# A change to a kernel

A Trainium2 kernel in raw Bass. Each change is traced through the code before it is run; then its result is given, and at the end why.

## The inputs

From the reference program:

~~~python
kernel_name = 'mk_flamingo_gated_d2_seqx_r8_11a623'
~~~

The reference program's inputs, by name, type and shape:

~~~text
x: float32 [16, 128, 128]
ctx_1024: float32 [16, 128, 128]
g_xattn: float32 [2]
g_ffn: float32 [2]
L0_xattn_Wq: float32 [128, 128]
L0_xattn_bq: float32 [128]
L0_xattn_Wk: float32 [128, 128]
L0_xattn_bk: float32 [128]
L0_xattn_Wv: float32 [128, 128]
L0_xattn_bv: float32 [128]
L0_xattn_Wo: float32 [128, 128]
L0_xattn_bo: float32 [128]
L0_ffn_router_w: float32 [128, 8]
L0_ffn_router_b: float32 [8]
L0_ffn_w1: float32 [8, 128, 1024]
L0_ffn_w2: float32 [8, 512, 128]
L1_xattn_w_q: float32 [128, 128]
L1_xattn_w_k: float32 [128, 128]
L1_xattn_w_v: float32 [128, 128]
L1_xattn_w_o: float32 [128, 128]
L1_ffn_W1: float32 [8, 128, 512]
L1_ffn_b1: float32 [8, 512]
L1_ffn_W2: float32 [8, 512, 128]
L1_ffn_b2: float32 [8, 128]
~~~

## The kernel

This version passes the check below. Parts that the changes do not touch are left out, as marked.

~~~python
import numpy as np
import concourse.bass as bass
from concourse import mybir
from contextlib import ExitStack
STOP = "end"
class Chain:
    def __init__(self, eng, sem):
        self.eng, self.sem, self.base, self.k, self.inside = eng, sem, 0, 0, None
    def link(self, ins):
        ins.then_inc(self.sem, 1)
        self.k += 1
        self.eng.wait_ge(self.sem, self.base + self.k)
    def enter(self, i, per):
        self.inside = (self.base + self.k, per)
        self.base, self.k = self.base + self.k + i * per, 0
    def leave(self, turns):
        start, per = self.inside
        assert self.k == per, (self.k, per)
        self.base, self.k, self.inside = start + per * turns, 0, None
class Lin:
    def __init__(self, j, a, b):
        self.j, self.a, self.b = j, a if j is not None else 0, b
    def __add__(self, n):
        return Lin(self.j, self.a, self.b + n)
    def __sub__(self, n):
        return self + -n
    def __mul__(self, n):
        return Lin(self.j, self.a * n, self.b * n)
    def value(self):
        return self.b if self.j is None else self.j * self.a + self.b
def wait(eng, sem, count):
    if isinstance(count, Lin):
        if count.b <= 0:
            assert count.j is None
            return
        count = count.value()
    elif count <= 0:
        return
    eng.wait_ge(sem, count)
FFN = (512, 512)
def build(nc, A, out):
    f32, bf16, i32 = mybir.dt.float32, mybir.dt.bfloat16, mybir.dt.int32
    ALU, ACT, AX = mybir.AluOpType, mybir.ActivationFunctionType, mybir.AxisListType.X
    ds = bass.ds
    NB, T, D = A["x"].shape
    H, HD = 16, 8
    NE = A["rw"].shape[1]
# ... lines 48 to 50 left out
    G, GB = 4, NB // 4
    GT = GB * T
    NTOK = NB * T
    K = NTOK // T + NE - 1
    KP = K + 1
    R = 4
    EPS = 1e-5
    NEWTON = 3
    ROUND = 1.5 * 2.0 ** 23
    PARTS = 3
    SK = PARTS * PARTS * HD
    HU = H // 2
    NU = 2 * NB
    VW = 32
    WARM = (26, 22, 30, 14, 44, 12, 4)
    ctx = ExitStack()
    def sb(name, shape, dt=f32):
        return ctx.enter_context(nc.sbuf_tensor(name, shape, dt))
    def sem(name):
        return ctx.enter_context(nc.semaphore(name))
    def bc(ap, at, n):
        shape = list(ap.shape)
        return ap.unsqueeze(at).broadcast_to(shape[:at] + [n] + shape[at:])
    def scratch(name, shape, dt=f32):
        return nc.dram_tensor(name, shape, dt, kind="Internal").ap()
    with ctx:
# ... lines 77 to 82 left out
        bank = [ctx.enter_context(nc.psum_tensor(f"bank{i}", [128, 512], f32)) for i in range(4)]
        pairA = ctx.enter_context(nc.psum_tensor("pairA", [128, 2, 512], f32))
        pairB = ctx.enter_context(nc.psum_tensor("pairB", [128, 2, 512], f32))
# ... lines 86 to 90 left out
        before = sb("before", [128, 128], bf16)
# ... lines 92 to 101 left out
        tg = sb("tg", [128, 4])
# ... lines 103 to 114 left out
        ctx_s = sb("ctx_s", [128, NB, D])
        big = sb("big", [128, NB, 128])
        ctxT = sb("ctxT", [128, NTOK])
        vals = sb("vals", [128, NB, D])
        vpad = sb("vpad", [128, 2, H, VW])
        qs = sb("qs", [SK, 2, H, 2 * T], bf16)
        ks = sb("ks", [SK, 2, H, 2 * T], bf16)
        prob = sb("prob", [128, 2, HU, T])
        negm = sb("negm", [128, 2, HU])
        mparts = sb("mparts", [128, 2, PARTS, HU], bf16)
        mrow = sb("mrow", [PARTS * HU, 2, T], bf16)
        osb = sb("osb", [128, 512])
        rl = sb("rl", [128, H])
        an = sb("an", [128, D])
        anT = sb("anT", [128, T])
# ... lines 130 to 142 left out
        parts = sb("parts", [128, G, PARTS, GT], bf16)
        res = sb("res", [128, 2, GT])
# ... lines 145 to 150 left out
        r16 = sb("r16", [128, 8, NB])
# ... lines 152 to 156 left out
        maxp = sb("maxp", [128, NB])
# ... lines 158 to 168 left out
        S = {}
        def s(name):
            if name not in S:
                S[name] = sem("s_" + name)
            return S[name]
        PE, DV, AC, SP, PO = [], [], [], [], []
        ch = {}
        def chain(eng, name):
            if name not in ch:
                ch[name] = Chain(eng, s("chain_" + name))
            return ch[name]
        MEAN, RSTD, NMR = (lnv[:, k, :] for k in (6, 3, 7))
        def stats(eng, b):
            return eng.bn_stats(st[:, b, :].rearrange("p a d -> p (a d)"), x[:, b, :].rearrange("p a d -> p (a d)"))
        def rstd(tag, last):
            def dve(eng):
                c = chain(eng, "dve")
                last(eng, c)
# ... lines 187 to 205 left out
        def normalise(tag, who):
            def dve(eng, b):
                return eng.tensor_scalar(xn[:, b, :], x[:, b, :], MEAN[:, b:b + 1], RSTD[:, b:b + 1], ALU.subtract, ALU.mult)
            def act(eng, b):
                return eng.activation(xn[:, b, :], x[:, b, :], ACT.Identity, bias=NMR[:, b:b + 1], scale=RSTD[:, b:b + 1])
# ... lines 211 to 216 left out
                def run(eng, mine=mine, name=name, one=one):
                    eng.wait_ge(s("rstd"), "abcd".index(tag) + 1)
                    for g in range(G):
                        for j in mine:
                            i = one(eng, g * GB + j)
                        i.then_inc(s(f"xn{name}"), 1)
                queue.append(run)
            def ready(eng, g):
                for name in sorted(set(who)):
                    eng.wait_ge(s(f"xn{name}"), before_[name] + g + 1)
            return ready
        def warm(eng, bank_, n):
            for _ in range(n):
                eng.matmul(bank_, onesb[:, :], fill_b[:, :], start=True, stop=True)
        def load_x(eng, g):
            eng.dma_start(x[:, g * GB:(g + 1) * GB, :], A["x"][g * GB:(g + 1) * GB].rearrange("b t d -> t b d")).then_inc(s(f"x_in{g}"), 16)
# ... lines 233 to 249 left out
        def loads_act(eng):
            for g in range(G // 2, G):
                load_x(eng, g)
            eng.dma_start(gates[:, :], A["gates"].broadcast_to((128, 4))).then_inc(s("gates"), 16)
            for g in range(G):
                eng.dma_start(ctx_s[:, g * GB:(g + 1) * GB, :], A["ctx"][g * GB:(g + 1) * GB].rearrange("b t d -> t b d")).then_inc(s(f"ctx{g}"), 16)
            eng.wait_ge(s("gates"), 16)
            eng.activation(tg[:, :], gates[:, :], ACT.Tanh).then_inc(s("tg"), 1)
        AC.append(loads_act)
        def consts(eng):
            eng.memset(onesb[:, :], 1.0)
            eng.memset(fill_b[:, :], 0.0).then_inc(s("fill"), 1)
            eng.memset(ident[:, :], 0.0).then_inc(s("c0"), 1)
            eng.wait_ge(s("c0"), 1)
            eng.affine_select(out=ident[:, :], in_=ident[:, :], compare_op=ALU.not_equal, fill=1.0,
                              base=0, pattern=[[-1, 128]], channel_multiplier=1).then_inc(s("ident"), 1)
            eng.memset(onehot_b[:, :, :], 0.0).then_inc(s("c0"), 1)
            eng.memset(onesf[:, :], 1.0)
            eng.memset(len_row[:, :], float(T))
            eng.wait_ge(s("c0"), 2)
            eng.affine_select(out=onehot_b[:, :, :], in_=onehot_b[:, :, :], compare_op=ALU.not_equal, fill=1.0,
                              base=0, pattern=[[1, NB], [-1, NB]], channel_multiplier=0).then_inc(s("onehot"), 1)
            eng.memset(before[:, :], 1.0)
            eng.memset(pick[:, :, :], 0.0)
            eng.iota(iota_e[:, :], pattern=[[1, NE]], base=0, channel_multiplier=0, allow_small_or_imprecise_dtypes=True)
# ... lines 275 to 284 left out
            for i in range(PARTS):
                eng.affine_select(out=pick[:, :, :], in_=pick[:, :, :], compare_op=ALU.not_equal, fill=1.0,
                                  base=-i * HU, pattern=[[-1, HU], [0, T]], channel_multiplier=1).then_inc(s("c0"), 1)
                eng.wait_ge(s("c0"), 4 + i)
            eng.tensor_copy(identb[:, :], ident[:, :])
            eng.memset(vpad[:, :, :, :], 0.0).then_inc(s("c0"), 1)
            eng.wait_ge(s("c0"), 4 + PARTS)
            eng.memset(vpad[:, :, :, HD:HD + 1], 1.0).then_inc(s("consts"), 1)
            eng.wait_ge(s("w1"), 16 * 9)
            eng.tensor_tensor(b2a[:, :], b2a[:, :], b2b[:, :], ALU.add).then_inc(s("b2pair"), 1)
# ... lines 295 to 298 left out
        def a_stats(eng, c):
            for b in range(NB):
                if b % GB == 0:
                    eng.wait_ge(s(f"x_in{b // GB}"), 16)
                i = stats(eng, slice(b, b + 1))
            c.link(i)
        rstd("a", a_stats)
        def a_weights(eng):
            eng.wait_ge(s("onehot"), 1)
            eng.tensor_tensor(ohr[:, :, :], onehot_b[:, :, :], bc(RSTD, 2, NB), ALU.mult).then_inc(s("ohr"), 1)
        DV.append(a_weights)
        def a_csum(eng):
            for g in range(G):
                eng.wait_ge(s("ctxT"), g + 1)
                i = eng.reduce_sum(sumsT[:, 1, g * GB:(g + 1) * GB], ctxT[:, g * GT:(g + 1) * GT].rearrange("p (b t) -> p b t", t=T), AX)
            i.then_inc(s("csum"), 1)
# ... lines 315 to 387 left out
        def a_pool(eng):
            eng.wait_ge(s("wvo"), 1)
            eng.wait_ge(s("xsum"), 1)
            eng.tensor_tensor(x[:, :, :], x[:, :, :], bc(bvo[:, :], 1, NB), ALU.add).then_inc(s("xb"), 1)
        PO.append(a_pool)
        def a_sp(eng):
            eng.wait_ge(s("band"), 1)
            eng.dma_start(band_d, band[:, :]).then_inc(s("band_d"), 16)
            eng.wait_ge(s("band_d"), 16)
            src = bass.AP(band_d.tensor, 0, [[1, T], [2 * T, NB], [1, T]])
            for g in range(G):
                eng.dma_start(big[:, g * GB:(g + 1) * GB, :], src[:, g * GB:(g + 1) * GB, :]).then_inc(s(f"C{g}"), 16)
        SP.append(a_sp)
        def k_act(eng):
            for g in range(G):
                eng.wait_ge(s("kr1"), g + 1)
                eng.activation(parts[:, g, 1, :], res[:, g % 2, :], ACT.Copy).then_inc(s("k2"), 1)
        AC.append(k_act)
        def k_dve(eng):
            def rest(g):
                eng.wait_ge(s("k2"), g + 1)
                eng.tensor_tensor(parts[:, g, 2, :], res[:, g % 2, :], parts[:, g, 1, :], ALU.subtract).then_inc(s("kp"), 1)
            for g in range(G):
                if g >= 2:
                    rest(g - 2)
                    eng.wait_ge(s("kp"), g - 1)
                eng.wait_ge(s("k1"), g + 1)
                eng.tensor_tensor(res[:, g % 2, :], bank[g], parts[:, g, 0, :], ALU.subtract).then_inc(s("kr1"), 1)
            rest(G - 2)
            rest(G - 1)
        DV.append(k_dve)
        def k_sp(eng):
            for g in range(G):
                eng.wait_ge(s("kp"), g + 1)
                for i in range(PARTS):
                    eng.dma_start(kstack_d[:, i, :, g * GT:(g + 1) * GT].rearrange("j p t -> p j t"), parts[:, g, :, :])\
                       .then_inc(s("kstack_d"), 16)
        SP.append(k_sp)
        def ctxmix_pe(eng):
            def mixed(g):
                eng.wait_ge(s("gt"), g + 1)
                if g >= 2:
                    eng.wait_ge(s("x1"), g - 1)
                for j in range(GB):
                    i = eng.matmul(bank[6 + g % 2][:, j * D:(j + 1) * D], gt[:, g % 2, j * T:(j + 1) * T], wvo[:, :], start=True, stop=True)
                i.then_inc(s("mix"), 1)
# ... lines 434 to 445 left out
        def ctxmix_act(eng):
            for g in range(G):
                eng.wait_ge(s("gtp"), g + 1)
                if g >= 2:
                    eng.wait_ge(s("mix"), g - 1)
                eng.activation(gt[:, g % 2, :], bank[4 + g % 2], ACT.Copy).then_inc(s("gt"), 1)
        AC.append(ctxmix_act)
        def ctxmix_dve(eng):
            eng.wait_ge(s("xb"), 1)
            for g in range(G):
                eng.wait_ge(s("mix"), g + 1)
                v = x[:, g * GB:(g + 1) * GB, :].rearrange("p b d -> p (b d)")
                eng.tensor_tensor(v, bank[6 + g % 2], v, ALU.add).then_inc(s("x1"), 1)
                eng.wait_ge(s("x1"), g + 1)
                for j in range(GB):
                    i = stats(eng, slice(g * GB + j, g * GB + j + 1))
            chain(eng, "dve").link(i)
        DV.append(ctxmix_dve)
        def finish(eng):
            eng.wait_ge(s("final"), 1)
            eng.dma_start(out.rearrange("b t d -> t b d"), x[:, :, :]).then_inc(s("out"), 16)
            eng.wait_ge(s("out"), 16)
        def done():
            def last(eng):
                eng.wait_ge(s("out"), 16)
            DV.append(lambda eng: chain(eng, "dve").link(eng.tensor_copy(lnv[:, 0, 0:1], ident[:, 0:1])))
            DV.append(lambda eng: eng.tensor_copy(lnv[:, 1, 0:1], ident[:, 0:1]).then_inc(s("final"), 1))
            SP.append(finish)
        def emit():
            with nc.Block() as block:
                for deco, steps in ((block.tensor, PE), (block.vector, DV), (block.scalar, AC), (block.sync, SP), (block.gpsimd, PO)):
                    def body(eng, steps=steps):
                        for f in steps:
                            f(eng)
                    deco(body)
# ... lines 481 to 486 left out
        def nearest(eng, c, dst, src):
            c.link(eng.tensor_scalar(dst, src, ROUND, None, ALU.add))
            c.link(eng.tensor_scalar(dst, dst, -ROUND, None, ALU.add))
        def values():
            def v_pe(eng):
                for g in range(G):
                    eng.wait_ge(s("xbT"), G)
                    if g >= 2:
                        eng.wait_ge(s("v"), g - 1)
                    for j in range(GB):
                        i = eng.matmul(bank[g % 2][:, j * 128:(j + 1) * 128], ctxT[:, g * GT + j * T:g * GT + (j + 1) * T], wv1[:, :],
                                       start=True, stop=True)
                    i.then_inc(s("vproj"), 1)
                eng.wait_ge(s("v"), G)
            PE.append(v_pe)
            def v_act(eng):
                for g in range(G):
                    eng.wait_ge(s("vproj"), g + 1)
                    eng.activation(vals[:, g * GB:(g + 1) * GB, :],
                                   bank[g % 2].rearrange("p (b d) -> p b d", b=GB), ACT.Copy).then_inc(s("v"), 1)
# ... lines 507 to 509 left out
            def pe(eng):
                eng.wait_ge(s("oh"), nth)
                eng.matmul(bank[3][:, 0:(NB + 1) * NE], before[:, :], ohb[:, :, :].rearrange("p b e -> p (b e)"), start=True, stop=False)
                for b in range(NB):
                    i = eng.matmul(bank[3][:, (b + 1) * NE:(NB + 1) * NE].rearrange("p (b e) -> p b e", e=NE), onesb[:, :],
                                   bc(ohb[:, b, :], 1, NB - b), start=False, stop=(b == NB - 1))
                i.then_inc(s("rank"), 1)
# ... lines 517 to 559 left out
            def pe2(eng):
                eng.wait_ge(s("hot"), nth)
                for b in range(NB):
                    i = eng.matmul(bank[4][:, 0:3 * KP], ohp[:, b, :], ohk[:, b, :, :].rearrange("p a k -> p (a k)"),
                                   start=(b == 0), stop=(b == NB - 1))
                i.then_inc(s("inv"), 1)
                warm(eng, bank[5], WARM[3])
            PE.append(pe2)
            def sp(eng):
                v = rows_d[tag].rearrange("(b t) d -> t b d", t=T)
                for g in range(G):
                    xn_ready(eng, g)
                    eng.dma_start(v[:, g * GB:(g + 1) * GB, :], xn[:, g * GB:(g + 1) * GB, :]).then_inc(s("rows_" + tag), 16)
            SP.append(sp)
        class Tile:
            def __init__(self, j, k):
                self.j, self.at = j, k
                self.k, self.r, self.turn = Lin(j, R, k), k % R, Lin(j, 1, k // R)
                self.first, self.last = (j is None and k == n for n in (0, K - 1))
                self.bank = k % 2
            def plus(self, d):
                return Tile(self.j, self.at + d)
        PEEL = R + 1
        TURNS = (K - PEEL) // R
        def tiles(step):
            def run(eng):
                for k in range(PEEL):
                    step(eng, Tile(None, k))
                with eng.Fori(0, TURNS) as j:
                    for k in range(PEEL, PEEL + R):
                        step(eng, Tile(j, k))
                for k in range(PEEL + TURNS * R, K):
                    step(eng, Tile(None, k))
            return run
# ... lines 594 to 597 left out
            def logits(g):
                eng.wait_ge(s("xbT"), g + 1)
                for b in range(g * GB, (g + 1) * GB):
                    i = eng.matmul(bank[6][:, b * NE:(b + 1) * NE], big[:, b, :], rw[:, :], start=True, stop=True)
                return i
# ... lines 603 to 613 left out
        def b_act(eng):
            for g in range(G):
                eng.wait_ge(s("xbTp"), g + 1)
                eng.wait_ge(s("gtp"), G)
                eng.activation(big[:, g * GB:(g + 1) * GB, :], bank[g % 2].rearrange("p (b t) -> p b t", b=GB), ACT.Copy)\
                   .then_inc(s("xbT"), 1)
            eng.wait_ge(s("shifted"), 1)
            eng.activation(lw[:, 1, :, :], lw[:, 0, :, :], ACT.Exp).then_inc(s("lexp"), 1)
        AC.append(b_act)
        def b_dve(eng):
# ... lines 624 to 626 left out
            c.link(eng.reduce_max(r16[:, 1, :], logit[:, :, :], AX))
            eng.tensor_tensor(lw[:, 0, :, :], logit[:, :, :], bc(r16[:, 1, :], 2, NE), ALU.subtract).then_inc(s("shifted"), 1)
            eng.wait_ge(s("consts"), 1)
            c.link(eng.tensor_tensor(oh[:, :, :], logit[:, :, :], bc(r16[:, 1, :], 2, NE), ALU.is_equal))
            c.link(eng.scalar_tensor_tensor(lw[:, 2, :, :], oh[:, :, :], -float(NE), bc(iota_e[:, :], 1, NB), ALU.mult, ALU.add))
            c.link(eng.tensor_reduce(r16[:, 2, :], lw[:, 2, :, :], AX, ALU.min))
            c.link(eng.tensor_scalar(r16[:, 3, :], r16[:, 2, :], float(NE), None, ALU.add))
            c.link(eng.tensor_tensor(oh[:, :, :], bc(iota_e[:, :], 1, NB), bc(r16[:, 3, :], 2, NE), ALU.is_equal))
            eng.tensor_copy(ohb[:, 0:NB, :], oh[:, :, :]).then_inc(s("oh"), 1)
            eng.wait_ge(s("lexp"), 1)
            c.link(eng.reduce_sum(r16[:, 4, :], lw[:, 1, :, :], AX))
            c.link(eng.reciprocal(r16[:, 5, :], r16[:, 4, :]))
            eng.tensor_scalar(maxp[:, :], r16[:, 5, :], tg[:, 2:3], None, ALU.mult)
        DV.append(b_dve)
        route("b", ready_b, values)
        def experts(tag, wts, steps):
            gated = steps == 1
            nth = "bd".index(tag) + 1
            CH = C0 if gated else C1
            UP = 2 * F0 if gated else F1
            WD = W0 if gated else W1
# ... lines 648 to 650 left out
            def ring(t, j):
                if gated:
                    return t.k, t.r, t.turn
                return t.k * 2 + j, (2 * t.r + j) % R, Lin(t.j, 2, (2 * t.at + j) // R)
            def weights(eng, t):
                for j in range(steps):
                    q, slot, use = ring(t, j)
                    e = eng.value_load(te_i[0:1, j, ds(t.k.value(), 1)], min_val=0, max_val=NE - 1)
                    wait(eng, n["yp"], q - R + 1)
                    eng.dma_start(wring[:, slot, 0:WD], wts[ds(e, 1)].rearrange("a p w -> (a p) w")).then_inc(w_in[slot], 16)
                    if not gated and j == 0:
                        wait(eng, n["y"], t.k - R + 1)
                        eng.dma_start(b2r[:, t.r, :], b2pair_d[ds(e, 1), :].broadcast_to((128, D))).then_inc(b2_in[t.r], 16)
            def sp(eng):
                eng.wait_ge(s("te"), nth)
                if not gated:
                    eng.wait_ge(s("b2pair_d"), 16)
                tiles(weights)(eng)
            SP.append(sp)
            def turn_over(eng, t):
                wait(eng, n["xT"], t.k)
                wait(eng, xt_in[t.r], (t.turn + 1) * 16)
                eng.transpose(bank[0][:, 0:T], xt[:, t.r, :], ident[:, :]).then_inc(n["xTp"], 1)
            def up(eng, t, j):
# ... lines 675 to 682 left out
                P = (pairA, pairB)[hb]
# ... lines 684 to 715 left out
            def act_step(eng, t):
                for j in range(steps):
                    q, slot, use = ring(t, j)
                    hb = t.bank if gated else j
                    P = (pairA, pairB)[hb]
# ... lines 721 to 735 left out
            def y_copy(eng, t):
                wait(eng, n["yp"], (t.k + 1) * steps)
                wait(eng, y_out[t.r], t.turn * 16)
                eng.activation(ysb[:, t.r, :], bank[1 + t.bank][:, 0:D], ACT.Copy).then_inc(n["y"], 1)
            AC.append(tiles(act_step))
            def y_add(eng, t):
                wait(eng, n["yp"], (t.k + 1) * steps)
                wait(eng, b2_in[t.r], (t.turn + 1) * 16)
                wait(eng, y_out[t.r], t.turn * 16)
                eng.tensor_tensor(ysb[:, t.r, :], bank[1 + t.bank][:, 0:D], b2r[:, t.r, :], ALU.add).then_inc(n["y"], 1)
            def xT(eng, t):
                wait(eng, n["xTp"], t.k + 1)
                wait(eng, n["h"], (t.k - 1) * steps)
                eng.tensor_copy(xtT[:, t.bank, :], bank[0][:, 0:T]).then_inc(n["xT"], 1)
            def dve_step(eng, t):
                if t.first:
                    xT(eng, t)
                for j in range(steps):
                    q, slot, use = ring(t, j)
                    hb = t.bank if gated else j
                    P = (pairA, pairB)[hb]
# ... lines 757 to 780 left out
            AHEAD = R - 1
            def gather(eng, t):
                wait(eng, n["xTp"], t.k - R + 1)
                eng.indirect_dma_start(out=xt[:, t.r, :], out_offset=None, in_=rows_d[tag],
                                       in_offset=bass.IndirectOffsetOnAxis(ap=inv_i[:, 0, t.at:t.at + 1], axis=0)).then_inc(xt_in[t.r], 16)
            def scatter(eng, t):
                wait(eng, n["y"], t.k + 1)
                eng.indirect_dma_start(out=back_d[tag], out_offset=bass.IndirectOffsetOnAxis(ap=inv_i[:, 1, t.at:t.at + 1], axis=0),
                                       in_=ysb[:, t.r, :], in_offset=None).then_inc(y_out[t.r], 16)
            def pool(eng):
                eng.wait_ge(s("gather"), nth)
                eng.wait_ge(s("rows_" + tag), 16 * G)
                every = [Tile(None, k) for k in range(K)]
                for t in every[:AHEAD]:
                    gather(eng, t)
                eng.wait_ge(s("scatter"), nth)
                for t in every:
                    if t.at + AHEAD < K:
                        gather(eng, every[t.at + AHEAD])
                    scatter(eng, t)
            PO.append(pool)
            def sp_back(eng):
                for r in range(R):
                    eng.wait_ge(y_out[r], 16 * ((K - r + R - 1) // R))
                v = back_d[tag][0:NTOK, :].rearrange("(b t) d -> t b d", t=T)
                for g in range(G):
                    eng.dma_start(ctx_s[:, g * GB:(g + 1) * GB, :], v[:, g * GB:(g + 1) * GB, :]).then_inc(s(f"back{g}"), 16)
            SP.append(sp_back)
        experts("b", A["wts0"], 1)
        def b_add(eng):
            for b in range(NB):
                if b % GB == 0:
                    eng.wait_ge(s(f"back{b // GB}"), 16)
                i = eng.scalar_tensor_tensor(x[:, b, :], ctx_s[:, b, :], maxp[:, b:b + 1], x[:, b, :], ALU.mult, ALU.add)
                if b % GB == GB - 1:
                    i.then_inc(s("x2"), 1)
                    eng.wait_ge(s("x2"), b // GB + 1)
                    for j in range(b - GB + 1, b + 1):
                        i = stats(eng, slice(j, j + 1))
            chain(eng, "dve").link(i)
        DV.append(b_add)
        if STOP == "B":
            DV.append(lambda eng: eng.wait_ge(s("x2"), G))
            SP.append(lambda eng: [eng.wait_ge(s("kstack_d"), 16 * G * PARTS)])
            done()
            emit()
            return
        rstd("c", lambda eng, c: None)
        ready_c = normalise("c", "DDAP")
        def q_pe(eng):
            eng.wait_ge(s("back0"), 16)
            warm(eng, bank[7], WARM[4])
            def product(g):
                eng.wait_ge(s("xcT"), g + 1)
                if g >= 2:
                    eng.wait_ge(s("qr1"), g - 1)
                eng.matmul(bank[2 + g % 2], wq1[:, :], big[:, g * GB:(g + 1) * GB, :].rearrange("p b t -> p (b t)"), start=True, stop=True)\
                   .then_inc(s("qproj"), 1)
            for g in range(G):
                ready_c(eng, g)
                if g >= 2:
                    eng.wait_ge(s("xcT"), g - 1)
                for j in range(GB):
                    i = eng.transpose(bank[g % 2][:, j * T:(j + 1) * T], xn[:, g * GB + j, :], ident[:, :])
                i.then_inc(s("xcTp"), 1)
                if g >= 1:
                    product(g - 1)
            product(G - 1)
            warm(eng, bank[7], WARM[5])
        PE.append(q_pe)
        QS = HD ** -0.5
        def q_act(eng):
            for g in range(G):
                eng.wait_ge(s("xcTp"), g + 1)
                eng.activation(big[:, g * GB:(g + 1) * GB, :].rearrange("p b t -> p (b t)"), bank[g % 2], ACT.Copy).then_inc(s("xcT"), 1)
                eng.wait_ge(s("qproj"), g + 1)
                eng.activation(parts[:, g, 0, :], bank[2 + g % 2], ACT.Copy, scale=QS).then_inc(s("q1"), 1)
                eng.wait_ge(s("qr1"), g + 1)
                eng.activation(parts[:, g, 1, :], res[:, g % 2, :], ACT.Copy).then_inc(s("q2"), 1)
        AC.append(q_act)
        def q_dve(eng):
            for g in range(G):
                eng.wait_ge(s("q1"), g + 1)
                if g >= 2:
                    eng.wait_ge(s("qp"), g - 1)
                eng.scalar_tensor_tensor(res[:, g % 2, :], bank[2 + g % 2], QS, parts[:, g, 0, :], ALU.mult, ALU.subtract).then_inc(s("qr1"), 1)
                eng.wait_ge(s("q2"), g + 1)
                eng.tensor_tensor(parts[:, g, 2, :], res[:, g % 2, :], parts[:, g, 1, :], ALU.subtract).then_inc(s("qp"), 1)
        DV.append(q_dve)
        BODY = 2 * GB
        LAG = 7
        class At:
            def __init__(self, j, turn, r):
                self.j, self.turn, self.r = j, Lin(j, 1, turn), r
                self.lo = BODY * turn + r
            def on(self, k):
                return self.j is not None or 0 <= self.lo - k < NU
            def unit(self, k):
                return Lin(self.j, BODY, self.lo - k)
            def batch(self, k):
                return Lin(self.j, BODY // 2, (self.lo - k) // 2)
            def half(self, k):
                return (self.r - k) % 2
            def pair(self, k):
                return ((self.r - k) // 2) % 2
        def units(step):
            def run(eng):
                for r in range(BODY):
                    step(eng, At(None, 0, r))
                with eng.Fori(0, NU // BODY - 1) as j:
                    for r in range(BODY):
                        step(eng, At(j, 1, r))
                for r in range(LAG):
                    step(eng, At(None, NU // BODY, r))
            return run
        def c_sp(eng):
            def write(g):
                eng.wait_ge(s("qp"), g + 1)
                for j in range(PARTS):
                    eng.dma_start(qstack_d[j, :, :, g * GT:(g + 1) * GT].rearrange("i p t -> p i t"), parts[:, g, :, :])\
                       .then_inc(s(f"qstack{g}"), 16)
            def load(pair, t_, d_):
                v = d_.rearrange("j i (d h) t -> (j i d) h t", h=H)
                eng.dma_start(t_[:, pair % 2, :, :], v[:, :, pair * 2 * T:(pair + 1) * 2 * T]).then_inc(s(f"qk{pair % 2}"), 16)
            eng.wait_ge(s("kstack_d"), 16 * PARTS * G)
            for pair in range(2):
                load(pair, ks, kstack_d)
            for g in range(G):
                write(g)
                if g == 0:
                    eng.wait_ge(s("qstack0"), 16 * PARTS)
                    for pair in range(2):
                        load(pair, qs, qstack_d)
            for pair in range(2, NB // 2):
                if pair % 2 == 0:
                    eng.wait_ge(s(f"qstack{pair // 2}"), 16 * PARTS)
                wait(eng, s("ST"), (pair - 1) * 4)
                load(pair, ks, kstack_d)
                load(pair, qs, qstack_d)
        SP.append(c_sp)
        def c_pe(eng):
            def heads(r):
                slot, off, u = (r // 4) % 2, ((r // 2) % 2) * T, r % 2
                return [(h, qs[:, slot, u * HU + h, off:off + T], ks[:, slot, u * HU + h, off:off + T]) for h in range(HU)]
            def step(eng, at):
                if at.on(1):
                    wait(eng, s("mparts"), at.unit(0))
                    wait(eng, s("mrow"), at.unit(1))
                    eng.transpose(mTp, mparts[:, at.half(1), :, :].rearrange("p i h -> p (i h)"), identb[:, :]).then_inc(s("mT"), 1)
                if at.on(0):
                    if at.r % 4 == 0:
                        wait(eng, s(f"qk{at.r // 4}"), (at.turn + 1) * 32)
                    wait(eng, s("mx"), at.unit(0))
                    for h, q_, k_ in heads(at.r):
                        i = eng.matmul(pairA[:, h // 4, (h % 4) * T:(h % 4 + 1) * T], q_, k_, start=True, stop=True)
                    i.then_inc(s("S"), 1)
                    if at.j is None and at.lo < 4:
                        warm(eng, bank[2], WARM[6])
                if at.on(1):
                    wait(eng, s("mrow"), at.unit(0))
                    wait(eng, s("P"), at.unit(1))
                    for h, q_, k_ in heads((at.r - 1) % BODY):
                        o = pairB[:, h // 4, (h % 4) * T:(h % 4 + 1) * T]
                        eng.matmul(o, k_, q_, start=True, stop=False)
                        i = eng.matmul(o, pick[:, h, :], mrow[:, at.half(1), :], start=False, stop=True)
                    i.then_inc(s("ST"), 1)
                if at.on(2):
                    u = at.half(2)
                    wait(eng, s("P"), at.unit(1))
                    if u == 0:
                        wait(eng, s("osb"), at.batch(2))
                        wait(eng, s("vp"), at.batch(0))
                    for h in range(HU):
                        hh = u * HU + h
                        i = eng.matmul(bank[1][32 * (hh % 4):32 * (hh % 4) + 32, (hh // 4) * T:(hh // 4 + 1) * T],
                                       vpad[:, at.pair(2), hh, :], prob[:, at.half(2), h, :], start=True, stop=True,
                                       tile_position=(0, 32 * (hh % 4)))
                    i.then_inc(s("O"), 1)
                if at.r % 2 == 0 and at.on(4):
                    wait(eng, s("osb"), at.batch(2))
                    wait(eng, s("an"), at.batch(4))
                    for j in range(4):
                        i = eng.transpose(bank[2][:, j * 128:(j + 1) * 128], osb[:, j * 128:(j + 1) * 128], ident[:, :])
                    i.then_inc(s("oT"), 1)
                if at.r % 2 == 1 and at.on(5):
                    wait(eng, s("an"), at.batch(3))
                    wait(eng, s("x3"), at.batch(5))
                    eng.transpose(bank[3][:, 0:T], an[:, :], ident[:, :]).then_inc(s("anTp"), 1)
                if at.r % 2 == 0 and at.on(6):
                    wait(eng, s("anT"), at.batch(4))
                    eng.matmul(bank[3][:, T:T + D], anT[:, :], wo1[:, :], start=True, stop=True).then_inc(s("proj"), 1)
            units(step)(eng)
        PE.append(c_pe)
        def c_act(eng):
            def step(eng, at):
                if at.on(1):
                    wait(eng, s("mT"), at.unit(0))
                    wait(eng, s("ST"), at.unit(2))
                    eng.activation(mrow[:, at.half(1), :], mTp, ACT.Copy).then_inc(s("mrow"), 1)
                if at.r % 2 == 0 and at.on(4):
                    wait(eng, s("O"), at.unit(2))
                    wait(eng, s("oT"), at.batch(4))
                    eng.activation(osb[:, :], bank[1], ACT.Copy).then_inc(s("osb"), 1)
                if at.on(1):
                    wait(eng, s("ST"), at.unit(0))
                    wait(eng, s("O"), at.unit(2))
                    eng.activation(prob[:, at.half(1), :, :].rearrange("p h t -> p (h t)"), pairB[:, :, :].rearrange("p a t -> p (a t)"), ACT.Exp)\
                       .then_inc(s("P"), 1)
                if at.r % 2 == 1 and at.on(5):
                    wait(eng, s("anTp"), at.batch(3))
                    wait(eng, s("proj"), at.batch(5))
                    eng.activation(anT[:, :], bank[3][:, 0:T], ACT.Copy).then_inc(s("anT"), 1)
            units(step)(eng)
        AC.append(c_act)
        def c_dve(eng):
            c = chain(eng, "dve")
            def step(eng, at):
                if at.on(0):
                    wait(eng, s("S"), at.unit(0) + 1)
                    m = negm[:, 0, :]
                    mp = mparts[:, at.half(0), :, :]
                    wait(eng, s("mT"), at.unit(1))
                    i = eng.reduce_max(m, pairA[:, :, :].rearrange("p a (h t) -> p (a h) t", t=T), AX)
                    i.then_inc(s("mx"), 1)
                    wait(eng, s("mx"), at.unit(0) + 1)
                    c.link(eng.tensor_scalar(mp[:, 0, :], m, -1.0, None, ALU.mult))
                    c.link(eng.scalar_tensor_tensor(negm[:, 1, :], m, -1.0, mp[:, 0, :], ALU.mult, ALU.subtract))
                    c.link(eng.tensor_copy(mp[:, 1, :], negm[:, 1, :]))
                    eng.tensor_tensor(mp[:, 2, :], negm[:, 1, :], mp[:, 1, :], ALU.subtract).then_inc(s("mparts"), 1)
                if at.r % 2 == 0 and at.on(4):
                    wait(eng, s("oT"), at.batch(2))
                    wait(eng, s("anTp"), at.batch(4))
                    v = bank[2].rearrange("p (h c) -> p h c", c=VW)
                    i = eng.reciprocal(rl[:, :], v[:, :, HD])
                    i.then_inc(s("rl"), 1)
                    wait(eng, s("rl"), at.batch(2))
                    eng.tensor_tensor(an[:, :].rearrange("p (h c) -> p h c", c=HD), v[:, :, 0:HD], bc(rl[:, :], 2, HD), ALU.mult)\
                       .then_inc(s("an"), 1)
                if at.r % 2 == 0 and at.on(6):
                    wait(eng, s("proj"), at.batch(4))
                    xb = x[:, ds(at.batch(6).value(), 1), :].rearrange("p a d -> p (a d)")
                    eng.tensor_tensor(xb, bank[3][:, T:T + D], xb, ALU.add).then_inc(s("x3"), 1)
                if at.r % 2 == 1 and at.on(7):
                    wait(eng, s("x3"), at.batch(7) + 1)
                    stats(eng, ds(at.batch(7).value(), 1)).then_inc(s("st_d"), 1)
            for r in range(BODY):
                step(eng, At(None, 0, r))
            with eng.Fori(0, G - 1) as j:
                c.enter(j, 3 * BODY)
                for r in range(BODY):
                    step(eng, At(j, 1, r))
            c.leave(G - 1)
            for r in range(LAG + 1):
                step(eng, At(None, NU // BODY, r))
        DV.append(c_dve)
        def c_pool(eng):
            eng.wait_ge(s("v"), G)
            def fill(turn, slot):
                b = turn * 2 + slot
                wait(eng, s("O"), (b - 1) * 2)
                eng.tensor_copy(vpad[:, slot, :, 0:HD], vals[:, ds(b.value(), 1), :].rearrange("p a (h d) -> p (a h) d", h=H))\
                   .then_inc(s("vp"), 1)
            fill(Lin(None, 0, 0), 0)
            fill(Lin(None, 0, 0), 1)
            with eng.Fori(0, NB // 2 - 1) as j:
                fill(Lin(j, 1, 1), 0)
                fill(Lin(j, 1, 1), 1)
        PO.append(c_pool)
        if STOP == "C":
            DV.append(lambda eng: eng.wait_ge(s("x3"), NB))
            done()
            emit()
            return
        rstd("d", lambda eng, c: eng.wait_ge(s("st_d"), NB))
        ready_d = normalise("d", "AAAP")
        def d_dve(eng):
# ... lines 1057 to 1071 left out
            nearest(eng, c, c_, a_)
            c.link(eng.tensor_tensor(d_, c_, a_, ALU.is_gt))
            c.link(eng.tensor_tensor(c_, c_, d_, ALU.subtract))
            c.link(eng.scalar_tensor_tensor(e_, c_, -float(NE), b_, ALU.mult, ALU.add))
            c.link(eng.tensor_tensor(oh[:, :, :], bc(iota_e[:, :], 1, NB), bc(e_, 2, NE), ALU.is_equal))
            eng.tensor_copy(ohb[:, 0:NB, :], oh[:, :, :]).then_inc(s("oh"), 1)
            eng.tensor_scalar(maxp[:, 0:1], tg[:, 3:4], 0.5, None, ALU.mult).then_inc(s("half_gate"), 1)
        DV.append(d_dve)
        route("d", ready_d)
        experts("d", A["wts1"], 2)
        def d_add(eng):
            eng.wait_ge(s("half_gate"), 1)
            for b in range(NB):
                if b % GB == 0:
                    eng.wait_ge(s(f"back{b // GB}"), 32)
                i = eng.scalar_tensor_tensor(x[:, b, :], ctx_s[:, b, :], maxp[:, 0:1], x[:, b, :], ALU.mult, ALU.add)
                if b % GB == GB - 1:
                    i.then_inc(s("x4"), 1)
        DV.append(d_add)
        def d_out(eng):
            o = out.rearrange("b t d -> t b d")
            for g in range(G):
                eng.wait_ge(s("x4"), g + 1)
                eng.dma_start(o[:, g * GB:(g + 1) * GB, :], x[:, g * GB:(g + 1) * GB, :]).then_inc(s("out"), 16)
            eng.wait_ge(s("out"), 16 * G)
        SP.append(d_out)
        emit()
_OUT = (16, 128, 128)
def kernel(x, ctx_1024, g_xattn, g_ffn, L0_xattn_Wq, L0_xattn_bq, L0_xattn_Wk, L0_xattn_bk, L0_xattn_Wv, L0_xattn_bv,
# ... lines 1101 to 1104 left out
    def rev(w):
        return w.reshape(*w.shape[:-1], 16, 8)[..., ::-1].reshape(w.shape)
    def dh(w):
        return w.reshape(128, 16, 8).transpose(0, 2, 1).reshape(128, 128)
    def rows(w):
        return w.reshape(8, -1, 128, 128).transpose(0, 2, 1, 3).reshape(8, 128, -1)
# ... lines 1111 to 1125 left out
    aps = {k: nc.dram_tensor("in_" + k, v.shape, mybir.dt.from_np(v.dtype), kind="ExternalInput").ap() for k, v in arrays.items()}
    out = nc.dram_tensor("out_x", _OUT, mybir.dt.float32, kind="ExternalOutput").ap()
# ... lines 1128 to 1131 left out
~~~

## The check

Each version is built for the chip and then run in the instruction-level simulator with its race detector on. The run must end, and the outputs must be finite and agree with the reference within bounds. A version can fail by a data race, a semaphore race, a deadlock, NaN or inf, wrong values, a read of memory that it has not written, or a refusal by the build. The simulator fills memory that was never written with NaN and refuses most reads of bytes that still belong to an earlier tile. The race detector takes semaphore waits and drains, with what follows from them, as order. Queue order serves between TensorE's matmuls and transposes, except in the row-tile case below; on another engine it does not order a compute instruction's write after an earlier compute instruction's read, whatever the distance. It also counts as data races, when nothing orders them, two engines on one PSUM bank and 32-partition quadrant, reads included; two matmuls from different row tiles of one tiling mode into one bank and quadrant; and two Pool instructions in which different Q7 cores both read or both write the same 16 partitions, the cores being counted from each operand's start partition. A wait on an engine's compute instruction covers its earlier compute instructions. Most reads of SBUF or PSUM bytes last written under another tensor's name are refused, padding included.

## Change 1, to the kernel above

~~~diff
--- before.py
+++ after.py
@@ -62,7 +62,7 @@
     HU = H // 2
     NU = 2 * NB
     VW = 32
-    WARM = (26, 22, 30, 14, 44, 12, 4)
+    WARM = (26, 22, 30, 14, 44, 0, 4)
     ctx = ExitStack()
     def sb(name, shape, dt=f32):
         return ctx.enter_context(nc.sbuf_tensor(name, shape, dt))
@@ -120,7 +120,9 @@
         qs = sb("qs", [SK, 2, H, 2 * T], bf16)
         ks = sb("ks", [SK, 2, H, 2 * T], bf16)
         prob = sb("prob", [128, 2, HU, T])
-        negm = sb("negm", [128, 2, HU])
+        maxi = sb("maxi", [128, 2, HU])
+        zeros = sb("zeros", [128, HU])
+        mrest = sb("mrest", [128, 2, HU])
         mparts = sb("mparts", [128, 2, PARTS, HU], bf16)
         mrow = sb("mrow", [PARTS * HU, 2, T], bf16)
         osb = sb("osb", [128, 512])
@@ -177,6 +179,7 @@
             if name not in ch:
                 ch[name] = Chain(eng, s("chain_" + name))
             return ch[name]
+        BY_DVE, BY_POOL = (0, 1), (2, 3)
         MEAN, RSTD, NMR = (lnv[:, k, :] for k in (6, 3, 7))
         def stats(eng, b):
             return eng.bn_stats(st[:, b, :].rearrange("p a d -> p (a d)"), x[:, b, :].rearrange("p a d -> p (a d)"))
@@ -265,6 +268,7 @@
                               base=0, pattern=[[-1, 128]], channel_multiplier=1).then_inc(s("ident"), 1)
             eng.memset(onehot_b[:, :, :], 0.0).then_inc(s("c0"), 1)
             eng.memset(onesf[:, :], 1.0)
+            eng.memset(zeros[:, :], 0.0)
             eng.memset(len_row[:, :], float(T))
             eng.wait_ge(s("c0"), 2)
             eng.affine_select(out=onehot_b[:, :, :], in_=onehot_b[:, :, :], compare_op=ALU.not_equal, fill=1.0,
@@ -636,7 +640,7 @@
             eng.wait_ge(s("lexp"), 1)
             c.link(eng.reduce_sum(r16[:, 4, :], lw[:, 1, :, :], AX))
             c.link(eng.reciprocal(r16[:, 5, :], r16[:, 4, :]))
-            eng.tensor_scalar(maxp[:, :], r16[:, 5, :], tg[:, 2:3], None, ALU.mult)
+            eng.tensor_scalar(maxp[:, :], r16[:, 5, :], tg[:, 2:3], None, ALU.mult).then_inc(s("maxp"), 1)
         DV.append(b_dve)
         route("b", ready_b, values)
         def experts(tag, wts, steps):
@@ -807,18 +811,33 @@
                     eng.dma_start(ctx_s[:, g * GB:(g + 1) * GB, :], v[:, g * GB:(g + 1) * GB, :]).then_inc(s(f"back{g}"), 16)
             SP.append(sp_back)
         experts("b", A["wts0"], 1)
-        def b_add(eng):
-            for b in range(NB):
-                if b % GB == 0:
-                    eng.wait_ge(s(f"back{b // GB}"), 16)
-                i = eng.scalar_tensor_tensor(x[:, b, :], ctx_s[:, b, :], maxp[:, b:b + 1], x[:, b, :], ALU.mult, ALU.add)
-                if b % GB == GB - 1:
-                    i.then_inc(s("x2"), 1)
-                    eng.wait_ge(s("x2"), b // GB + 1)
-                    for j in range(b - GB + 1, b + 1):
-                        i = stats(eng, slice(j, j + 1))
+        def gated_add(eng, sem_, gate):
+            c = chain(eng, "pool")
+            for g in range(G):
+                eng.wait_ge(s(f"back{g}"), 16 if gate.shape[1] == NB else 32)
+                mine = slice(g * GB + BY_POOL[0], g * GB + BY_POOL[-1] + 1)
+                got = ctx_s[:, mine, :]
+                if gate.shape[1] == NB:
+                    c.link(eng.tensor_tensor(got, got, bc(gate[:, mine], 2, D), ALU.mult))
+                else:
+                    c.link(eng.tensor_scalar(got, got, gate, None, ALU.mult))
+                eng.tensor_tensor(x[:, mine, :], x[:, mine, :], got, ALU.add).then_inc(sem_, 1)
+        def b_pool(eng):
+            eng.wait_ge(s("maxp"), 1)
+            gated_add(eng, s("x2P"), maxp[:, :])
+        PO.append(b_pool)
+        def b_dve2(eng):
+            for g in range(G):
+                eng.wait_ge(s(f"back{g}"), 16)
+                for b in (g * GB + j for j in BY_DVE):
+                    i = eng.scalar_tensor_tensor(x[:, b, :], ctx_s[:, b, :], maxp[:, b:b + 1], x[:, b, :], ALU.mult, ALU.add)
+                i.then_inc(s("x2D"), 1)
+                eng.wait_ge(s("x2D"), g + 1)
+                eng.wait_ge(s("x2P"), g + 1)
+                for j in range(GB):
+                    i = stats(eng, slice(g * GB + j, g * GB + j + 1))
             chain(eng, "dve").link(i)
-        DV.append(b_add)
+        DV.append(b_dve2)
         if STOP == "B":
             DV.append(lambda eng: eng.wait_ge(s("x2"), G))
             SP.append(lambda eng: [eng.wait_ge(s("kstack_d"), 16 * G * PARTS)])
@@ -850,22 +869,29 @@
         PE.append(q_pe)
         QS = HD ** -0.5
         def q_act(eng):
-            for g in range(G):
-                eng.wait_ge(s("xcTp"), g + 1)
-                eng.activation(big[:, g * GB:(g + 1) * GB, :].rearrange("p b t -> p (b t)"), bank[g % 2], ACT.Copy).then_inc(s("xcT"), 1)
-                eng.wait_ge(s("qproj"), g + 1)
-                eng.activation(parts[:, g, 0, :], bank[2 + g % 2], ACT.Copy, scale=QS).then_inc(s("q1"), 1)
-                eng.wait_ge(s("qr1"), g + 1)
-                eng.activation(parts[:, g, 1, :], res[:, g % 2, :], ACT.Copy).then_inc(s("q2"), 1)
+            for g in range(G + 2):
+                if g < G:
+                    eng.wait_ge(s("xcTp"), g + 1)
+                    eng.activation(big[:, g * GB:(g + 1) * GB, :].rearrange("p b t -> p (b t)"), bank[g % 2], ACT.Copy).then_inc(s("xcT"), 1)
+                if 1 <= g < G + 1:
+                    eng.wait_ge(s("qproj"), g)
+                    eng.activation(parts[:, g - 1, 0, :], bank[2 + (g - 1) % 2], ACT.Copy, scale=QS).then_inc(s("q1"), 1)
+                if 1 <= g - 1:
+                    eng.wait_ge(s("qr1"), g - 1)
+                    eng.activation(parts[:, g - 2, 1, :], res[:, g % 2, :], ACT.Copy).then_inc(s("q2"), 1)
         AC.append(q_act)
         def q_dve(eng):
-            for g in range(G):
-                eng.wait_ge(s("q1"), g + 1)
-                if g >= 2:
-                    eng.wait_ge(s("qp"), g - 1)
-                eng.scalar_tensor_tensor(res[:, g % 2, :], bank[2 + g % 2], QS, parts[:, g, 0, :], ALU.mult, ALU.subtract).then_inc(s("qr1"), 1)
+            def rest(g):
                 eng.wait_ge(s("q2"), g + 1)
                 eng.tensor_tensor(parts[:, g, 2, :], res[:, g % 2, :], parts[:, g, 1, :], ALU.subtract).then_inc(s("qp"), 1)
+            for g in range(G):
+                if g >= 2:
+                    rest(g - 2)
+                    eng.wait_ge(s("qp"), g - 1)
+                eng.wait_ge(s("q1"), g + 1)
+                eng.scalar_tensor_tensor(res[:, g % 2, :], bank[2 + g % 2], QS, parts[:, g, 0, :], ALU.mult, ALU.subtract).then_inc(s("qr1"), 1)
+            rest(G - 2)
+            rest(G - 1)
         DV.append(q_dve)
         BODY = 2 * GB
         LAG = 7
@@ -890,7 +916,7 @@
                 with eng.Fori(0, NU // BODY - 1) as j:
                     for r in range(BODY):
                         step(eng, At(j, 1, r))
-                for r in range(LAG):
+                for r in range(LAG + 1):
                     step(eng, At(None, NU // BODY, r))
             return run
         def c_sp(eng):
@@ -919,6 +945,7 @@
                 load(pair, qs, qstack_d)
         SP.append(c_sp)
         def c_pe(eng):
+            eng.wait_ge(s("qr1"), G)
             def heads(r):
                 slot, off, u = (r // 4) % 2, ((r // 2) % 2) * T, r % 2
                 return [(h, qs[:, slot, u * HU + h, off:off + T], ks[:, slot, u * HU + h, off:off + T]) for h in range(HU)]
@@ -993,20 +1020,11 @@
             units(step)(eng)
         AC.append(c_act)
         def c_dve(eng):
-            c = chain(eng, "dve")
             def step(eng, at):
                 if at.on(0):
                     wait(eng, s("S"), at.unit(0) + 1)
-                    m = negm[:, 0, :]
-                    mp = mparts[:, at.half(0), :, :]
-                    wait(eng, s("mT"), at.unit(1))
-                    i = eng.reduce_max(m, pairA[:, :, :].rearrange("p a (h t) -> p (a h) t", t=T), AX)
-                    i.then_inc(s("mx"), 1)
-                    wait(eng, s("mx"), at.unit(0) + 1)
-                    c.link(eng.tensor_scalar(mp[:, 0, :], m, -1.0, None, ALU.mult))
-                    c.link(eng.scalar_tensor_tensor(negm[:, 1, :], m, -1.0, mp[:, 0, :], ALU.mult, ALU.subtract))
-                    c.link(eng.tensor_copy(mp[:, 1, :], negm[:, 1, :]))
-                    eng.tensor_tensor(mp[:, 2, :], negm[:, 1, :], mp[:, 1, :], ALU.subtract).then_inc(s("mparts"), 1)
+                    wait(eng, s("mparts"), at.unit(1))
+                    eng.reduce_max(maxi[:, at.half(0), :], pairA[:, :, :].rearrange("p a (h t) -> p (a h) t", t=T), AX).then_inc(s("mx"), 1)
                 if at.r % 2 == 0 and at.on(4):
                     wait(eng, s("oT"), at.batch(2))
                     wait(eng, s("anTp"), at.batch(4))
@@ -1023,6 +1041,26 @@
                 if at.r % 2 == 1 and at.on(7):
                     wait(eng, s("x3"), at.batch(7) + 1)
                     stats(eng, ds(at.batch(7).value(), 1)).then_inc(s("st_d"), 1)
+            units(step)(eng)
+        DV.append(c_dve)
+        def c_pool(eng):
+            c = chain(eng, "pool")
+            eng.wait_ge(s("v"), G)
+            def step(eng, at):
+                if at.on(0):
+                    wait(eng, s("mx"), at.unit(0) + 1)
+                    wait(eng, s("mT"), at.unit(1))
+                    m, rest, mp = maxi[:, at.half(0), :], mrest[:, at.half(0), :], mparts[:, at.half(0), :, :]
+                    eng.tensor_tensor(mp[:, 0, :], zeros[:, :], m, ALU.subtract)
+                    c.link(eng.tensor_tensor(rest, zeros[:, :], m, ALU.subtract))
+                    c.link(eng.tensor_tensor(rest, rest, mp[:, 0, :], ALU.subtract))
+                    c.link(eng.tensor_tensor(mp[:, 1, :], rest, zeros[:, :], ALU.subtract))
+                    eng.tensor_tensor(mp[:, 2, :], rest, mp[:, 1, :], ALU.subtract).then_inc(s("mparts"), 1)
+                if at.r % 2 == 1 and at.on(1):
+                    b = at.batch(1)
+                    wait(eng, s("O"), (b - 1) * 2)
+                    eng.tensor_copy(vpad[:, at.pair(1), :, 0:HD], vals[:, ds(b.value(), 1), :].rearrange("p a (h d) -> p (a h) d", h=H))\
+                       .then_inc(s("vp"), 1)
             for r in range(BODY):
                 step(eng, At(None, 0, r))
             with eng.Fori(0, G - 1) as j:
@@ -1030,21 +1068,7 @@
                 for r in range(BODY):
                     step(eng, At(j, 1, r))
             c.leave(G - 1)
-            for r in range(LAG + 1):
-                step(eng, At(None, NU // BODY, r))
-        DV.append(c_dve)
-        def c_pool(eng):
-            eng.wait_ge(s("v"), G)
-            def fill(turn, slot):
-                b = turn * 2 + slot
-                wait(eng, s("O"), (b - 1) * 2)
-                eng.tensor_copy(vpad[:, slot, :, 0:HD], vals[:, ds(b.value(), 1), :].rearrange("p a (h d) -> p (a h) d", h=H))\
-                   .then_inc(s("vp"), 1)
-            fill(Lin(None, 0, 0), 0)
-            fill(Lin(None, 0, 0), 1)
-            with eng.Fori(0, NB // 2 - 1) as j:
-                fill(Lin(j, 1, 1), 0)
-                fill(Lin(j, 1, 1), 1)
+            step(eng, At(None, NU // BODY, 0))
         PO.append(c_pool)
         if STOP == "C":
             DV.append(lambda eng: eng.wait_ge(s("x3"), NB))
@@ -1075,23 +1099,27 @@
             c.link(eng.scalar_tensor_tensor(e_, c_, -float(NE), b_, ALU.mult, ALU.add))
             c.link(eng.tensor_tensor(oh[:, :, :], bc(iota_e[:, :], 1, NB), bc(e_, 2, NE), ALU.is_equal))
             eng.tensor_copy(ohb[:, 0:NB, :], oh[:, :, :]).then_inc(s("oh"), 1)
-            eng.tensor_scalar(maxp[:, 0:1], tg[:, 3:4], 0.5, None, ALU.mult).then_inc(s("half_gate"), 1)
+            eng.tensor_scalar(maxp[:, 0:1], tg[:, 3:4], 0.5, None, ALU.mult).then_inc(s("maxp"), 1)
         DV.append(d_dve)
         route("d", ready_d)
         experts("d", A["wts1"], 2)
         def d_add(eng):
-            eng.wait_ge(s("half_gate"), 1)
-            for b in range(NB):
-                if b % GB == 0:
-                    eng.wait_ge(s(f"back{b // GB}"), 32)
-                i = eng.scalar_tensor_tensor(x[:, b, :], ctx_s[:, b, :], maxp[:, 0:1], x[:, b, :], ALU.mult, ALU.add)
-                if b % GB == GB - 1:
-                    i.then_inc(s("x4"), 1)
+            eng.wait_ge(s("maxp"), 2)
+            for g in range(G):
+                eng.wait_ge(s(f"back{g}"), 32)
+                for b in (g * GB + j for j in BY_DVE):
+                    i = eng.scalar_tensor_tensor(x[:, b, :], ctx_s[:, b, :], maxp[:, 0:1], x[:, b, :], ALU.mult, ALU.add)
+                i.then_inc(s("x4D"), 1)
         DV.append(d_add)
+        def d_pool(eng):
+            eng.wait_ge(s("maxp"), 2)
+            gated_add(eng, s("x4P"), maxp[:, 0:1])
+        PO.append(d_pool)
         def d_out(eng):
             o = out.rearrange("b t d -> t b d")
             for g in range(G):
-                eng.wait_ge(s("x4"), g + 1)
+                eng.wait_ge(s("x4D"), g + 1)
+                eng.wait_ge(s("x4P"), g + 1)
                 eng.dma_start(o[:, g * GB:(g + 1) * GB, :], x[:, g * GB:(g + 1) * GB, :]).then_inc(s("out"), 16)
             eng.wait_ge(s("out"), 16 * G)
         SP.append(d_out)
~~~

### Trace

1. Hunks, in order.
- `WARM[5]` goes 12 → 0, so the second warm-up in `q_pe` issues nothing.
- `negm` is replaced by `maxi` [128,2,8], `zeros` [128,8] and `mrest` [128,2,8]. `BY_DVE, BY_POOL` are new. `consts` sets `zeros` to 0.
- `b_dve` increments `maxp`. `b_add` splits into Pool `gated_add` (`x2P`) and `b_dve2` (`x2D`).
- `q_act` and `q_dve` are pipelined (`parts`, `res`, banks 0-3, `q1`, `q2`, `qr1`, `qp`).
- `units` ends with `LAG + 1` steps. `c_pe` first waits `qr1` for 4.
- In its `at.on(0)` branch `c_dve` keeps only `reduce_max`. The three-part split moves to `c_pool`, which already had the `vpad` fills; the "dve" chain's loop use becomes the "pool" chain's.
- `half_gate` becomes `maxp` at 2. `d_add` splits into `x4D` and `x4P`, and `d_out` waits on both.

2. Sizes: NB = 16, GB = 4, G = 4, HU = 8, NU = 32, BODY = 8, K = NTOK // T + NE - 1. `negm` was 64 B per partition; the new tensors are 64 + 32 + 64 = 160 B, so growth is 96 B. The whole total cannot be formed from the printed lines.

3. `zeros`: who writes it before Pool reads it? The memset is on Pool in `consts`, and the later `eng.wait_ge(s("c0"), 4 + i)` waits on later Pool instructions. A wait covers earlier ones, and these are ordered ahead of `c_pool`. The Trainium skill's GPSIMD page warns that consecutive Pool instructions are no barrier between Q7 cores. Every new Pool operand starts at partition 0 and spans 128, so core k stays on its own 16 partitions, and each read after write here has a semaphore wait anyway.

4. `b_pool`: `maxp` count 1 comes after r16[5] was linked, and DVE's earlier `x1` writes are covered by that increment. For g = 0: `back0` ≥ 16, `mine` = 2:4, `got` [128,2,128], and `bc(gate[:, mine], 2, D)` has the same shape. The multiply is linked, then the add reads `got` and increments `x2P`. All operands are SBUF, so Pool may use them. DVE takes batches 0 and 1 and waits `x2D` and `x2P` at g + 1 before its four stats. At g = 3 the slices are 14:16 and 12, 13. The final link covers all of it, so normalise "c", which waits `rstd`, sees finished x. (The body of `rstd` is partly left out.)

5. Could `q_act` and `q_dve` deadlock? By hand:
- ACT g=0: `xcT` 1. g=1: `xcT` 2, `qproj` ≥ 1, `q1` 1. g=2: `xcT` 3, `qproj` ≥ 2, `q1` 2, `qr1` ≥ 1, `q2` 1. g=3: `xcT` 4, `qproj` ≥ 3, `q1` 3, `qr1` ≥ 2, `q2` 2. g=4: `qproj` ≥ 4, `q1` 4, `q2` 3. g=5: `qr1` ≥ 4, `q2` 4.
- DVE: `qr1` 1, `qr1` 2, `rest(0)` on `q2` 1, then `q1` ≥ 3, `qr1` 3, `rest(1)`, `q1` ≥ 4, `qr1` 4, `rest(2)`, `rest(3)`.
- PE: `product(2)` needs `xcT` ≥ 3 and `qr1` ≥ 1; `product(3)` needs `xcT` ≥ 4 and `qr1` ≥ 2.
Every wait points at something earlier, so no cycle.

6. Banks and `res` in that phase. ACT reads bank 2 + u%2 for unit u, and DVE reads the same bank only after `q1`. Unit u's product is written after `qr1` ≥ u - 1, so unit u-2's readers are done. ACT on unit u and DVE on u-1 use different banks. `res[:, g % 2, :]` for unit g-2 has matching parity. Before its rewrite, `rest(g - 2)` has waited `q2`, and `qp` ≥ g - 1 covers DVE's own read. That closes both ACT's and DVE's reads.

7. Entry to phase C: PE writes banks 1, 2, 3 (warm, O, transposes). ACT's reads of banks 0 and 1 are covered by `xcT` ≥ 4 in `product(3)`. The last reads of banks 2 and 3 are closed by the added `eng.wait_ge(s("qr1"), G)`, which also covers ACT's since `qr1` follows `q1`. The location of `mTp` is left out, but its handshake (`mT`, `mrow`) is unchanged.

8. The split, unit u. Pool waits `mx` ≥ u + 1 and `mT` ≥ u - 1, so transposes through u-2 have released `mparts[half]`. `mp[0]` = bf16(-m) and `rest` = -m; the link on the second covers the first. Then `rest` -= `mp[0]`, link; `mp[1]` = bf16(rest), link; `mp[2]`, `mparts` + 1. The values match the old three parts. Is `maxi[half]` overwritten while Pool still reads it? DVE waits `mparts` ≥ u - 1, meaning Pool finished unit u-2. `rest[half]` at u + 2 is protected by unit u + 1's links, which come after unit u's last read.

9. Removed DVE links: does `rl` lose its order? Reciprocal for batch n overwrites what batch n-1's multiply read. `wait(eng, s("anTp"), at.batch(4))` requires n transposes, and PE's n-th waited for `an` ≥ n, so that multiply is complete. `an` itself is released by the same wait. The in-place add on x is followed by `x3` ≥ batch + 1 before stats. `pairA` is released to PE by `mx` ≥ u, as earlier.

10. Chain arithmetic on Pool: 4 links in `b_pool`, then 3 × 8 = 24 in the peeled turn, making 28. `enter` gives base 28 + 24j, k = 0; each turn links 24, so the assertion in `leave` holds; base is 28 + 72 = 100. The closing `step(eng, At(None, 4, 0))` has lo = 32, not below NU, and r even, so it does nothing. `gated_add` for "d" continues at 101, agreeing with 100 real increments, if no left-out Pool step bypasses the object.

11. `vpad` fills: odd lo, b = (lo - 1)/2. lo=1: b=0, wait of -2 returns. lo=9 (loop, j=0): b=4, slot 0, `O` ≥ 6, so units 4 and 5 of batch 2 are read. lo=31: b=15. PE at lo = 2b + 2 wants `vp` ≥ b + 1, supplied at Pool step 2b + 1, which needs `mx` ≥ 2b + 2 from S at PE step 2b + 1. PE step 2b + 1 needs `mparts` ≥ 2b + 1, from Pool step 2b. No cycle. PE at lo=32 needs `mparts` 32, which Pool gave at lo=31.

12. `units` with eight tail steps: r=7 gives lo=39; lo-7 = 32 is outside NU and all smaller lags too, so it is empty. `st_d` fires at lo = 7, 9, …, 37, sixteen times, meeting `wait_ge(s("st_d"), NB)`.

13. Phase D: `maxp` reaches 2 from DVE alone, after `x2P` waits covered Pool's earlier reads of `maxp`. `gate.shape[1]` is 1, so `back` is awaited at 32 and `tensor_scalar` takes a [128,1] scalar. ACT's and Pool's normalise reads of x precede through `xn`, row DMAs, gathers and `back`. `d_out` waits both halves before each store.

14. No fault was found. The riskiest new access is Pool's reading of `maxi[half]` against DVE's refill, closed by `wait(eng, s("mparts"), at.unit(1))`; next is the lost link before `rl`, closed through `anTp`. Residual risk lies in left-out lines and the builder's handling of the Pool operands. The forecast is that the version will pass.

Verdict before the run: it passes the check (chance of passing: 86 in 100).

### Result

The version passed the check.

## Why change 1 passed

A near version failed with a data race:

~~~text
PsumBankConflict: PSUM bank conflict (core 0): PE WRITE(bank2) and the earlier Activation READ(bank2) both use PSUM bank 2, partitions 0-31, and nothing orders them: the earlier instruction is Activation instruction #101 and engine PE is only synchronized with Activation instructions through #100.
Prior Instruction I-3149 : ACT Activation wait:S[s_qproj]>=3 out=[dt.bfloat16@parts_set+3072:[[6144, 128], [1, 512]]] in=[dt.float32@bank2_set:[[512, 128], [1, 512]], 0, 0.3535533905932738, 0] func=ActivationFunctionType.Copy  update:S[s_q1]++1
[cut]
~~~

From that version to this one:

~~~diff
--- before.py
+++ after.py
@@ -122,4 +122,5 @@
         prob = sb("prob", [128, 2, HU, T])
         maxi = sb("maxi", [128, 2, HU])
+        zeros = sb("zeros", [128, HU])
         mrest = sb("mrest", [128, 2, HU])
         mparts = sb("mparts", [128, 2, PARTS, HU], bf16)
@@ -268,4 +269,5 @@
             eng.memset(onehot_b[:, :, :], 0.0).then_inc(s("c0"), 1)
             eng.memset(onesf[:, :], 1.0)
+            eng.memset(zeros[:, :], 0.0)
             eng.memset(len_row[:, :], float(T))
             eng.wait_ge(s("c0"), 2)
@@ -944,4 +946,5 @@
         SP.append(c_sp)
         def c_pe(eng):
+            eng.wait_ge(s("qr1"), G)
             def heads(r):
                 slot, off, u = (r // 4) % 2, ((r // 2) % 2) * T, r % 2
@@ -1049,8 +1052,8 @@
                     wait(eng, s("mT"), at.unit(1))
                     m, rest, mp = maxi[:, at.half(0), :], mrest[:, at.half(0), :], mparts[:, at.half(0), :, :]
-                    eng.tensor_scalar(mp[:, 0, :], m, -1.0, None, ALU.mult)
-                    c.link(eng.tensor_scalar(rest, m, -1.0, None, ALU.mult))
+                    eng.tensor_tensor(mp[:, 0, :], zeros[:, :], m, ALU.subtract)
+                    c.link(eng.tensor_tensor(rest, zeros[:, :], m, ALU.subtract))
                     c.link(eng.tensor_tensor(rest, rest, mp[:, 0, :], ALU.subtract))
-                    c.link(eng.tensor_copy(mp[:, 1, :], rest))
+                    c.link(eng.tensor_tensor(mp[:, 1, :], rest, zeros[:, :], ALU.subtract))
                     eng.tensor_tensor(mp[:, 2, :], rest, mp[:, 1, :], ALU.subtract).then_inc(s("mparts"), 1)
                 if at.r % 2 == 1 and at.on(1):
~~~

The weakest place is the seam between the re-pipelined `q_act` and the attention loop. In the earlier order ACT issued `xcT` 4 only after its group-2 reads, so `product(3)`'s `wait_ge(s("xcT"), g + 1)` carried PE past ACT's last read of bank 2. The new order issues `xcT` 4 first and reads bank 2 for unit 2 afterwards.

The near version shows the hole. Its message names ACT #101, waiting `s_qproj>=3`, writing `parts` at +3072 (group 2) and reading bank 2, with PE synchronized only through #100. By the code #100 is the `xcT` 4 activation. The PE write is not named by instruction; the first in the printed code is likely `warm(eng, bank[2], WARM[6])` at `lo` = 0. There `qk0` proves only `qp` ≥ 1 and the `mx` wait is for 0.

This version has `eng.wait_ge(s("qr1"), G)` at the head of `c_pe`. DVE's fourth `qr1` waits `q1` ≥ 4, so it covers ACT's and DVE's reads of banks 2 and 3. The deciding rule, in the message and in the Trainium skill's PSUM page, is that two engines on one bank and quadrant must be ordered, reads included. A collision on the chip is not run.

The trace in hindsight. The forecast was right. Step 7 decided it: it names the added `qr1` wait as what closes "the last reads of banks 2 and 3", which is the line the near version lacked. The closing step ranks `maxi` as the riskiest access instead; that order is sound by `wait(eng, s("mparts"), at.unit(1))`, but the near run shows the danger at bank 2. Step 4 leaned on the partly hidden `rstd`, step 7 on the hidden location of `mTp`, and step 10 on left-out Pool steps not bypassing the chain. The pass settles, for the simulator, the Pool operands and the chain count of 100.

To carry over. When a producer loop is software-pipelined, recheck which earlier reads each existing semaphore count still covers, and follow every PSUM bank to its first write in the next phase, warm-up matmuls included.
